# A change to a kernel

A Trainium2 kernel in Tile for eight cores. Each change is traced through the code before it is run; then its result is given, and at the end why.

## The inputs

From the reference program:

~~~python
kernel_name = 'mk_seq_preln_d1_jaxref_r8_2bed22'
~~~

The reference program's inputs, by name, type and shape, before any split over the cores:

~~~text
L0_attn_x: bfloat16 [2, 2048, 128]
L0_attn_in_proj_w: bfloat16 [128, 512]
L0_attn_conv_w: bfloat16 [256, 4]
L0_attn_conv_b: bfloat16 [256]
L0_attn_x_proj_w: bfloat16 [256, 40]
L0_attn_dt_proj_w: bfloat16 [8, 256]
L0_attn_dt_proj_b: bfloat16 [256]
L0_attn_A_log: bfloat16 [256, 16]
L0_attn_D: bfloat16 [256]
L0_attn_out_proj_w: bfloat16 [256, 128]
L0_attn_ln_g: bfloat16 [128]
L0_attn_ln_b: bfloat16 [128]
L0_ffn_centroids: bfloat16 [8, 128]
L0_ffn_gamma: bfloat16 [8, 128]
L0_ffn_beta: bfloat16 [8, 128]
L0_ffn_W1: bfloat16 [8, 512, 128]
L0_ffn_b1: bfloat16 [8, 512]
L0_ffn_W2: bfloat16 [8, 128, 512]
L0_ffn_b2: bfloat16 [8, 128]
~~~

## The kernel

This version passes the check below.

~~~python
from concourse import mybir
import concourse.bass as bass
F32 = mybir.dt.float32
BF = mybir.dt.bfloat16
U32 = mybir.dt.uint32
AF = mybir.ActivationFunctionType
OP = mybir.AluOpType
RG = [list(range(8))]
NCH = 4
TC = 512
TL = 64
PAD = 32
EPS = 1e-5
NEG = -1e30
DLY = 2
LOOK = 4
def input_shard_spec():
    return {
        "L0_attn_dt_proj_w": (None, "core_b"),
        "L0_attn_dt_proj_b": ("core_b",),
        "L0_attn_A_log": ("core_b", "hbm"),
        "L0_attn_D": ("core_b",),
    }
def kernel(tc, ins, outs):
    nc = tc.nc
    V, S, G, PE, SY = nc.vector, nc.scalar, nc.gpsimd, nc.tensor, nc.sync
    I = {k[3:]: v[tuple(slice(None) for _ in v.shape)] for k, v in ins.items()}
    out = outs[0][:, :, :]
    from contextlib import ExitStack
    with ExitStack() as st:
        P = st.enter_context(tc.sbuf_pool(name="const", bufs=1))
        W = st.enter_context(tc.sbuf_pool(name="work", bufs=2))
        DR = st.enter_context(tc.tile_pool(name="dr", bufs=1, space=bass.MemoryType.DRAM))
        PJ = st.enter_context(tc.psum_pool(name="pj", bufs=3))
        YP = st.enter_context(tc.psum_pool(name="yp", bufs=1))
        TR = st.enter_context(tc.psum_pool(name="tr", bufs=1))
        HP = st.enter_context(tc.psum_pool(name="hp", bufs=2))
        MO = st.enter_context(tc.psum_pool(name="mo", bufs=1))
        xb = P.tile([128, PAD + NCH * TC], BF, name="xb")
        wt = P.tile([128, 8, 1024], BF, name="wt")
        ys = P.tile([128, NCH, 8, TL], BF, name="ys")
        yr = P.tile([128, NCH, 8, TL], BF, name="yr")
        fs_ = P.tile([128, NCH, 128], BF, name="fs_")
        fin = P.tile([128, NCH, 8, 128], BF, name="fin")
        st.enter_context(tc.manual_schedule())
        cc = st.enter_context(tc.collective(replica_groups=RG, shared_outs=[xb[:, PAD:], wt[:], yr[:], fin[:]], sems=3 * NCH + 1))
        SX, SW, SYR, SF = cc.sems[0:NCH], cc.sems[NCH], cc.sems[NCH + 1:2 * NCH + 1], cc.sems[2 * NCH + 1:3 * NCH + 1]
        one = P.tile([128, 1], F32, name="one")
        G.memset(one[:], 1.0)
        idf = P.tile([128, 128], F32, name="idf")
        G.memset(idf[:], 1.0)
        G.affine_select(out=idf[:], in_=idf[:], compare_op=OP.is_equal, fill=0.0, base=0,
                        pattern=[[-1, 128]], channel_multiplier=1)
        nh = P.tile([128, 8], F32, name="nh")
        G.memset(nh[:], -0.5)
        iou = P.tile([128, 8], U32, name="iou")
        G.iota(iou[:], pattern=[[1, 8]], base=0, channel_multiplier=0)
        mb = P.tile([128, 8, 512], BF, name="mb")
        ohT = [P.tile([128, 128], BF, name=f"ohT{k}") for k in range(2)]
        nid = P.tile([8, 8], F32, name="nid")
        pidg = G.partition_id()
        gb = (pidg >> 1) & 1
        go = 1 - gb
        G.tensor_scalar(nid[:], idf[0:8, 0:8], 1.0, -NEG, OP.subtract, OP.mult)
        for t in ohT:
            G.memset(t[:], 0.0)
        G.memset(mb[:, 0:4, :], 0.0)
        x0 = P.tile([128, 2, 4, 128], BF, name="x0")
        xv0 = I["attn_x"].rearrange("b (c p k) d -> b c p k d", c=NCH, k=4)
        SY.dma_start(out=x0[:, 0], in_=xv0[0, 0])
        SY.dma_start(out=x0[:, 1], in_=xv0[1, 0])
        rowa = P.tile([6, 128], BF, name="rowa")
        rows = P.tile([24, 128], BF, name="rows")
        alog = P.tile([128, 8], BF, name="alog")
        cwb = P.tile([128, 2, 512], BF, name="cwb")
        dtw = P.tile([8, 128], BF, name="dtw")
        ip = P.tile([128, 2, 2, 128], BF, name="ip")
        wx = P.tile([128, 2, 40], BF, name="wx")
        S.dma_start(out=rowa[0:1, :], in_=I["attn_ln_g"].unsqueeze(0))
        S.dma_start(out=cwb[:].rearrange("p b f -> p (b f)"),
                    in_=I["attn_conv_w"].rearrange("d k -> (d k)").unsqueeze(0).broadcast_to((128, 1024)))
        S.dma_start(out=rowa[1:2, :], in_=I["attn_ln_b"].unsqueeze(0))
        S.dma_start(out=rowa[2:4, :], in_=I["attn_conv_b"].rearrange("(b d) -> b d", b=2))
        S.activation(one[:], one[:], AF.Sqrt)
        S.dma_start(out=rowa[4:5, :], in_=I["attn_dt_proj_b"].unsqueeze(0))
        S.dma_start(out=rowa[5:6, :], in_=I["attn_D"].unsqueeze(0))
        S.dma_start(out=dtw[:], in_=I["attn_dt_proj_w"][:, :])
        SY.dma_start(out=wx[:], in_=I["attn_x_proj_w"].rearrange("(b d) c -> d b c", b=2))
        SY.dma_start(out=ip[:].rearrange("p z b d -> p (z b d)"), in_=I["attn_in_proj_w"][:, :])
        pid = SY.partition_id()
        xt = P.tile([128, NCH, 128], BF, name="xt")
        xv = I["attn_x"].rearrange("b (c r t) d -> b r t c d", c=NCH, r=8)
        SY.dma_start(out=xt[0:64, :, :], in_=xv[0, bass.ds(pid, 1)].squeeze(0))
        SY.dma_start(out=xt[64:128, :, :], in_=xv[1, bass.ds(pid, 1)].squeeze(0))
        SY.dma_start(out=alog[:], in_=I["attn_A_log"][:, :])
        w1r = P.tile([128, 4, 128], BF, name="w1r")
        SY.dma_start(out=w1r[:], in_=I["ffn_W1"][bass.ds(pid, 1)].squeeze(0).rearrange("(k f) d -> f k d", k=4))
        w2r = P.tile([128, 512], BF, name="w2r")
        SY.dma_start(out=w2r[:], in_=I["ffn_W2"][bass.ds(pid, 1)].squeeze(0))
        b1t = P.tile([8, 512], BF, name="b1t")
        SY.dma_start(out=b1t[:], in_=I["ffn_b1"][:, :])
        SY.dma_start(out=rows[0:8, :], in_=I["ffn_gamma"][:, :])
        SY.dma_start(out=rows[8:16, :], in_=I["ffn_beta"][:, :])
        SY.dma_start(out=rows[16:24, :], in_=I["ffn_centroids"][:, :])
        wo = P.tile([128, 2, 128], BF, name="wo")
        SY.dma_start(out=wo[:], in_=I["attn_out_proj_w"].rearrange("(b d) m -> d b m", b=2))
        b2 = P.tile([128, 128], BF, name="b2")
        wrm = P.tile([128, 512], BF, name="wrm")
        V.memset(wrm[:], 0.0)
        V.memset(b2[:], 0.0)
        SY.dma_start(out=b2[0:8, :], in_=I["ffn_b2"][:, :])
        idb = P.tile([128, 128], BF, name="idb")
        sel = P.tile([16, 8, 128], BF, name="sel")
        avg = P.tile([128, 128], F32, name="avg")
        V.memset(xb[:, 0:PAD], 0.0)
        V.memset(avg[:], 1.0 / 128)
        V.tensor_copy(idb[:], idf[:])
        pidv = V.partition_id()
        va = (pidv >> 2) & 1
        vb = (pidv >> 1) & 1
        vo = 1 - vb
        vh = pidv & 1
        V.tensor_copy(sel[:], idb[0:16, 0:8].unsqueeze(2).broadcast_to((16, 8, 128)))
        def warm(k):
            for _ in range(k):
                w = PJ.tile([128, 512], F32, name="wps", tag="pj")
                PE.matmul(w[:], wrm[:, 0:128], wrm[:], start=True, stop=True)
        def lnstat(src, name):
            st6 = P.tile([128, 4, 6], F32, name="st" + name)
            mv = P.tile([128, 4, 2], F32, name="mv" + name)
            for c in range(4):
                V.bn_stats(st6[:, c, :], src[:, c, :])
            for c in range(4):
                V.bn_aggr(mv[:, c, :], st6[:, c, :])
            rs = P.tile([128, 2, 4], F32, name="rs" + name)
            V.tensor_scalar(rs[:, 0, :], mv[:, :, 1], 1.0 + EPS, EPS * EPS, OP.mult, OP.add)
            V.tensor_scalar(rs[:, 1, :], mv[:, :, 1], EPS, None, OP.add)
            return mv, rs
        warm(16)
        pa = P.tile([128, 6], F32, name="pa")
        pps0 = TR.tile([128, 6], BF, name="pps0", tag="tr")
        PE.transpose(pps0[:], rowa[:], idb[0:6, 0:6])
        xh = P.tile([128, 4, 128], F32, name="xh")
        x0o = x0[:, bass.ds(va, 1)].squeeze(1)
        mv0, rs0 = lnstat(x0o, "a")
        rq0 = P.tile([128, 2, 4], F32, name="rq0")
        S.activation(rq0[:], rs0[:], AF.Sqrt)
        am = P.tile([128, 8], F32, name="am")
        S.activation(am[:], alog[:], AF.Exp)
        S.activation(one[:], one[:], AF.Silu)
        wk = P.tile([128, 2, 4, 128], BF, name="wk")
        for j, v in ((0, gb), (1, go)):
            G.tensor_tensor(wk[:, j, :, :], ip[:, 0, bass.ds(v, 1), :].broadcast_to((128, 4, 128)),
                            cwb[:, bass.ds(v, 1), :].squeeze(1).rearrange("p (d k) -> p k d", k=4), OP.mult)
        wxx = P.tile([128, 2, 24], BF, name="wxx")
        for s, v in ((0, vb), (1, vo)):
            V.tensor_copy(wxx[:, s, 0:8], wx[:, bass.ds(v, 1), 0:8].squeeze(1))
            V.tensor_copy(wxx[:, s, 8:24].rearrange("p (s n) -> p s n", s=2),
                          wx[:, bass.ds(v, 1), 8:40].squeeze(1).rearrange("p (s h n) -> p s h n", s=2, h=2)[:, :, bass.ds(vh, 1), :].squeeze(2))
        wdT = P.tile([8, 2, 128], BF, name="wdT")
        wdp = HP.tile([8, 2, 128], BF, name="wdp", tag="hp")
        for s in range(2):
            PE.transpose(wdp[:, s, :], wxx[:, s, 0:8], idb[:])
        rr0 = P.tile([128, 2, 4], F32, name="rr0")
        V.reciprocal(rr0[:], rq0[:])
        tph = [PJ.tile([128, 2, 128], F32, name="tp", tag="pj") for _ in range(2)]
        for k in range(4):
            V.tensor_scalar(xh[:, k, :], x0o[:, k, :], mv0[:, k, 0:1], rr0[:, 0, k:k + 1], OP.subtract, OP.mult)
            PE.transpose(tph[k // 2][:, k % 2, :], xh[:, k, :], idf[:])
        V.tensor_copy(pa[:], pps0[:])
        LNG, LNB, DTB, DD = pa[:, 0:1], pa[:, 1:2], pa[:, 4:5], pa[:, 5:6]
        V.tensor_copy(wdT[:], wdp[:])
        xb0 = xb[:, PAD:PAD + TC].rearrange("p (t k) -> p k t", k=4)
        V.tensor_scalar(xb0[:, 0:2, :], tph[0][:], LNG, LNB, OP.mult, OP.add)
        S.activation(xb0[:, 2:4, :], tph[1][:], AF.Identity, scale=LNG, bias=LNB)
        CB = P.tile([128, 2], F32, name="cb")
        V.tensor_copy(CB[:, 0:1], pa[:, 2:4][:, bass.ds(vb, 1)])
        V.tensor_copy(CB[:, 1:2], pa[:, 2:4][:, bass.ds(vo, 1)])
        wdq = HP.tile([128, 2, 128], F32, name="wdq", tag="hp")
        for s in range(2):
            PE.matmul(wdq[:, s, :], wdT[:, s, :], dtw[:], start=True, stop=True)
        wd = P.tile([128, 2, 2, 128], BF, name="wd")
        V.tensor_copy(wd[:, 0], wdq[:])
        V.tensor_tensor(wd[:, 1], wdq[:], wd[:, 0], OP.subtract)
        mv, rsb = lnstat(xt, "b")
        rr = P.tile([128, 2, 4], F32, name="rr")
        G.tensor_tensor(rr[:].rearrange("p a c -> p (a c)"), rsb[:].rearrange("p a c -> p (a c)"), nh[:], OP.pow)
        G.memset(mb[:, 4:8, :], 0.0)
        def mbrow(*es):
            for e in es:
                G.tensor_scalar(mb[0:8, e, :], b1t[:], idf[0:8, e:e + 1], nid[:, e:e + 1], OP.mult, OP.add)
        mbrow(0, 1, 2)
        V.tensor_scalar(am[:], am[:], -1.0, None, OP.mult)
        wz = P.tile([128, 128], BF, name="wz")
        V.tensor_copy(wz[:], ip[:, 1, bass.ds(vb, 1), :].squeeze(1))
        xs = P.tile([128, NCH, 2, 4, TL], BF, name="xs")
        tpx = MO.tile([128, 3, 128], F32, name="tpx", tag="mop")
        def xn_prep():
            for c in range(1, NCH):
                V.tensor_scalar(xh[:, c, :], xt[:, c, :], mv[:, c, 0:1], rr[:, 0, c:c + 1], OP.subtract, OP.mult)
                PE.transpose(tpx[:, c - 1, :], xh[:, c, :], idf[:])
        def xn_send(c):
            src = tpx[:, c - 1, :].rearrange("p (a t) -> p a t", a=2).unsqueeze(2).broadcast_to((128, 2, 4, TL))
            V.tensor_scalar(xs[:, c], src, LNG, LNB, OP.mult, OP.add)
            dst = xb[:, PAD + c * TC:PAD + (c + 1) * TC].rearrange("p (r t) -> p r t", r=8)
            inc = cc.remote_dma_broadcast_einops(dst, xs[:, c].rearrange("p a x t -> p (a x) t"), remote_sem=SX[c],
                                                 rearrange="R p S f -> S p R f")
            cc.wait_inc(SX[c], inc, acquire=[xb[:, PAD + c * TC:PAD + (c + 1) * TC]])
        ddg = P.tile([128, 128], BF, name="ddg")
        dh = P.tile([128, 1], F32, name="dh")
        cen = P.tile([128, 8], F32, name="cen")
        pc = P.tile([128, 24], F32, name="pc")
        GAM, BET, CEN = pc[:, 0:8], pc[:, 8:16], pc[:, 16:24]
        def late_params():
            V.tensor_scalar(dh[:], DD, 0.5, None, OP.mult)
            V.tensor_scalar(ddg[:], idb[:], dh[:], None, OP.mult)
            pps = TR.tile([128, 24], BF, name="pps", tag="tr")
            PE.transpose(pps[:], rows[:], idb[0:24, 0:24])
            V.tensor_copy(pc[:], pps[:])
            cm = TR.tile([128, 8], F32, name="cm", tag="tr")
            PE.matmul(cm[:], avg[:], CEN, start=True, stop=True)
            V.tensor_tensor(cen[:], CEN, cm[:], OP.subtract)
        uo = P.tile([128, NCH, TC], BF, name="uo")
        ux = P.tile([128, NCH, TC], BF, name="ux")
        zs = P.tile([128, NCH, TC], F32, name="zs")
        dbc = P.tile([16, NCH, TC], BF, name="dbc")
        de = P.tile([128, NCH, TC], F32, name="de")
        du = P.tile([128, NCH, TC], BF, name="du")
        xv1 = P.tile([128, NCH, 128], F32, name="xv1")
        def conv(c, s):
            dst = (uo, ux)[s]
            ps = PJ.tile([128, TC], F32, name="ps", tag="pj")
            for k in range(4):
                o = PAD + c * TC - 3 + k
                PE.matmul(ps[:], wk[:, s, k, :], xb[:, o:o + TC], start=(k == 0), stop=(k == 3))
            S.activation(dst[:, c, :], ps[:], AF.Silu, bias=CB[:, s:s + 1])
        def zproj(c):
            ps = PJ.tile([128, TC], F32, name="ps", tag="pj")
            PE.matmul(ps[:], wz[:], xb[:, PAD + c * TC:PAD + (c + 1) * TC], start=True, stop=True)
            S.activation(zs[:, c, :], ps[:], AF.Silu)
        dps = {}
        def dtproj(c):
            ps = PJ.tile([128, TC], F32, name="psd", tag="pj")
            for i, (x, s, j) in enumerate(((uo, 0, 0), (uo, 0, 1), (ux, 1, 0), (ux, 1, 1))):
                PE.matmul(ps[:], wd[:, j, s, :], x[:, c, :], start=(i == 0), stop=(i == 3))
            dps[c] = ps
        xps = {}
        def xproj(c):
            ps = PJ.tile([16, TC], F32, name="psx", tag="pj")
            PE.matmul(ps[:], wxx[:, 0, 8:24], uo[:, c, :], start=True, stop=False)
            PE.matmul(ps[:], wxx[:, 1, 8:24], ux[:, c, :], start=False, stop=True)
            xps[c] = ps
            if c > 0:
                S.activation(dbc[:, c, :], ps[:], AF.Copy)
        def softplus(c):
            S.activation(de[:, c, :], dps[c][:], AF.Softplus, bias=DTB)
            (V if c <= 1 else G).tensor_tensor(du[:, c, :], de[:, c, :], uo[:, c, :], OP.mult)
        bc = {}
        scr = {}
        def bstore(c):
            scr[c] = DR.tile([16, TC], BF, name=f"scr{c}")
            SY.dma_start(out=scr[c][:], in_=dbc[:, c, :])
        def bload(c, *parts, after=None):
            for s in parts:
                bc[c, s] = W.tile([128, 4, TC], BF, name=f"bc{s}")
                ld = SY.dma_start(out=bc[c, s][:], in_=scr[c][s * 4:s * 4 + 4, :].unsqueeze(0).broadcast_to((128, 4, TC)))
                if after is not None:
                    tc.add_manual_dep(ld.ins, after.ins.name, mybir.DependencyInfo(mybir.DependencyClass.Sync, mybir.DependencyReason.DATA),
                                      reason="keeps the DMA queues free for the exchange")
        das, hh, yps = {}, {}, {}
        def expo(c, n):
            da = W.tile([128, TC], F32, name="da", bufs=8)
            S.activation(da[:], de[:, c, :], AF.Exp, scale=am[:, n:n + 1])
            das[c, n] = da
        bps = {}
        def bsel(n):
            bps[n] = HP.tile([128, TC], F32, name="bp", tag="hp")
            PE.matmul(bps[n][:], sel[:, n, :], dbc[:, 0, :], start=True, stop=True)
        dbs = {}
        def dbu(c, n):
            db = W.tile([128, TC], BF, name="db", bufs=4)
            V.tensor_tensor(db[:], du[:, c, :], bps[n][:] if c == 0 and n < 4 else bc[c, n // 4][:, n % 4, :], OP.mult)
            dbs[c, n] = db
        def scan(c, n):
            h = W.tile([128, TC], BF, name="h", bufs=12)
            q = W.tile([128, TC], BF, name="q", bufs=8)
            init = 0.0 if c == 0 else hh[c - 1, n][:, TC - 1:TC]
            si[c, n] = V.tensor_tensor_scan(h[:], das[c, n][:], dbs[c, n][:], init, OP.mult, OP.add)
            hh[c, n] = h
            G.tensor_tensor(q[:], h[:], bc[c, 2 + n // 4][:, n % 4, :], OP.mult)
            qs[c, n] = q
        qs, si = {}, {}
        def acc(i):
            c, n = i // 8, i % 8
            if n == 0:
                yps[c] = YP.tile([128, TC], F32, name="yp")
                PE.matmul(yps[c][:], ddg[:], uo[:, c, :], start=True, stop=False)
            PE.matmul(yps[c][:], idb[:], qs[c, n][:], start=False, stop=(n == 7))
        def yout(c):
            V.tensor_tensor(ys[:, c].rearrange("p s t -> p (s t)"), yps[c][:], zs[:, c, :], OP.mult)
            inc = cc.remote_dma_broadcast_einops(yr[:, c], ys[:, c], remote_sem=SYR[c], rearrange="R p S f -> S p R f")
            cc.wait_inc(SYR[c], inc, acquire=[yr[:, c]])
        m = {}
        def moe_steps(c):
            d = m[c] = {}
            t = lambda name, sh, dt=F32: d.setdefault(name, W.tile(sh, dt, name=name))
            def proj():
                d["po"] = TR.tile([128, 128], F32, name="po", tag="tr")
                for a in range(2):
                    for k in range(4):
                        PE.matmul(d["po"][a * 64:(a + 1) * 64, :], yr[:, c, 4 * a + k, :], wo[:, k // 2, :], start=(k == 0), stop=(k == 3))
                V.tensor_tensor(t("x1", [128, 128])[:], d["po"][:], xv1[:, c, :], OP.add)
                tp = TR.tile([128, 128], F32, name="tpf", tag="tr")
                PE.transpose(tp[:], d["x1"][:], idf[:])
                S.activation(t("xT", [128, 128])[:], tp[:], AF.Copy)
                d["sc"] = TR.tile([128, 8], F32, name="sc", tag="tr")
                PE.matmul(d["sc"][:], d["xT"][:], cen[:], start=True, stop=True)
            def stats():
                V.bn_stats(t("s6", [128, 6])[:], d["x1"][:])
            def aggr():
                V.bn_aggr(t("m2", [128, 2])[:], d["s6"][:])
            def var():
                r2, m2 = t("r2", [128, 2]), d["m2"]
                V.tensor_scalar(r2[:, 0:1], m2[:, 1:2], 1.0 + EPS, EPS * EPS, OP.mult, OP.add)
                V.tensor_scalar(r2[:, 1:2], m2[:, 1:2], EPS, None, OP.add)
                G.tensor_tensor(t("r3", [128, 2])[:], r2[:], nh[:, 0:2], OP.pow)
            def norm():
                x1, m2, r3 = d["x1"], d["m2"], d["r3"]
                V.tensor_scalar(t("f", [128, 128])[:], x1[:], m2[:, 0:1], r3[:, 1:2], OP.subtract, OP.mult)
                V.tensor_scalar(t("fb", [128, 128], BF)[:], x1[:], m2[:, 0:1], r3[:, 0:1], OP.subtract, OP.mult)
                fbp = PJ.tile([128, 128], BF, name="fbp", tag="pj")
                PE.transpose(fbp[:], d["fb"][:], idb[:])
                S.activation(t("fbT", [128, 128], BF)[:], fbp[:], AF.Copy)
                t("he", [128, 8, 128], BF)
            def affine(*es):
                for e in es:
                    k = (2, 2, 0, (0, 1, 1, 2)[e % 4])[c]
                    if k == 0:
                        S.activation(d["he"][:, e, :], d["fbT"][:], AF.Identity, scale=GAM[:, e:e + 1], bias=BET[:, e:e + 1])
                    else:
                        (V, G)[k - 1].tensor_scalar(d["he"][:, e, :], d["fbT"][:], GAM[:, e:e + 1], BET[:, e:e + 1], OP.mult, OP.add)
            def resid():
                V.tensor_tensor(d["x1"][:], d["x1"][:], d["f"][:], OP.add)
            def top():
                V.tensor_copy(t("scs", [128, 8])[:], d["sc"][:])
                V.max(t("mx", [128, 8])[:], d["scs"][:])
            def gate():
                V.tensor_scalar(t("al", [128, 1])[:], d["mx"][:, 0:1], d["r3"][:, 1:2], None, OP.mult)
                S.activation(d["al"][:], d["al"][:], AF.Exp, scale=-1.0)
            def topi():
                V.max_index(t("ix", [128, 8], U32)[:], d["mx"][:], d["scs"][:])
            def onehot():
                V.tensor_tensor(t("oh", [128, 8], BF)[:], iou[:], d["ix"][:, 0:1].broadcast_to((128, 8)), OP.is_equal)
                ohp = PJ.tile([8, 128], BF, name="ohp", tag="pj")
                PE.transpose(ohp[:], d["oh"][:], idb[:])
                S.activation(ohT[c % 2][0:8, :], ohp[:], AF.Copy)
                t("hd", [128, 32, 128], BF)
            def gate0():
                V.tensor_scalar(d["al"][:], d["al"][:], 1.0, None, OP.add)
            def gate1():
                V.reciprocal(d["al"][:], d["al"][:])
            e = lambda *ks: (lambda: [m5(c, k) for k in ks])
            if c == NCH - 1:
                for f in (proj, stats, top, aggr, topi, var, onehot, norm, lambda: affine(*range(8)), resid, gate, gate0, gate1):
                    f()
                return {0: [e(k) for k in range(9)] + [lambda: m6(c)]}
            h = lambda *ks: (lambda: affine(*ks))
            return {6: [proj], 7: [stats], 8: [aggr], 9: [var, top], 10: [topi], 11: [norm], 12: [onehot, h(0, 1)], 13: [resid], 14: [gate, h(2, 3)],
                    16: [e(0), h(4, 5)], 17: [e(1)], 18: [gate0, e(2), h(6, 7)], 19: [gate1, e(3)], 20: [e(4)], 21: [e(5)], 22: [e(6)],
                    23: [e(7)], 24: [e(8)], 25: [lambda: m6(c)]}
        def m5(c, e):
            d = m[c]
            if e < 8:
                hp = HP.tile([128, 4, 128], F32, name="hp", tag="hp")
                for k in range(4):
                    PE.matmul(hp[:, k, :], wt[:, e, k * 128:(k + 1) * 128], d["he"][:, e, :], start=True, stop=False)
                    PE.matmul(hp[:, k, :], mb[:, e, k * 128:(k + 1) * 128], ohT[c % 2][:], start=False, stop=True)
                S.activation(d["hd"][:, e * 4:e * 4 + 4, :], hp[:], AF.Relu)
            if e == 0:
                d["mo"] = MO.tile([128, 128], F32, name="mop", tag="mop")
                PE.matmul(d["mo"][:], ohT[c % 2][:], b2[:], start=True, stop=False)
            else:
                for j in range(4 * (e - 1), 4 * e):
                    PE.matmul(d["mo"][:], d["hd"][:, j, :], wt[:, e - 1, 512 + (j % 4) * 128:512 + (j % 4 + 1) * 128],
                              start=False, stop=(j == 31))
        ov = out.rearrange("b (c r t) d -> c b t r d", c=NCH, r=8)
        def m6(c):
            d = m[c]
            V.scalar_tensor_tensor(fs_[:, c, :], d["mo"][:], d["al"][:], d["x1"][:], OP.mult, OP.add)
            inc = cc.remote_dma_broadcast_einops(fin[:, c], fs_[:, c], remote_sem=SF[c], repeat="R p f -> S p R f")
            cc.wait_inc(SF[c], inc, acquire=[fin[:, c]])
            for b in range(2):
                (SY, S)[b if c == NCH - 1 else 0].dma_start(out=ov[c, b], in_=fin[b * 64:(b + 1) * 64, c])
        wn = P.tile([128, 1024], BF, name="wn")
        def weights():
            for j, src in ((0, [w1r[:, k, :] for k in range(4)]), (1, [w2r[:, k * 128:(k + 1) * 128] for k in range(4)])):
                t1 = TR.tile([128, 512], BF, name="t1", tag="tr")
                for k in range(4):
                    PE.transpose(t1[:, k * 128:(k + 1) * 128], src[k], idb[:])
                V.tensor_copy(wn[:, j * 512:(j + 1) * 512], t1[:])
        def weights_send():
            inc = cc.remote_dma_broadcast_einops(wt[:], wn[:], remote_sem=SW, repeat="R p f -> S p R f")
            cc.wait_inc(SW, inc, acquire=[wt[:]])
        def xres(c):
            V.tensor_scalar(xv1[:, c, :], xt[:, c, :], mv[:, c, 0:1], rr[:, 1, c:c + 1], OP.subtract, OP.mult)
            G.tensor_tensor(xv1[:, c, :], xv1[:, c, :], xt[:, c, :], OP.add)
        conv(0, 0)
        conv(0, 1)
        S.activation(one[:], one[:], AF.Softplus)
        dtproj(0)
        xn_prep()
        xproj(0)
        xn_send(1)
        V.tensor_copy(dbc[:, 0, :], xps[0][:])
        bstore(0)
        bload(0, 2, 1)
        bsel(0)
        bsel(1)
        softplus(0)
        dbu(0, 0)
        for n in range(8):
            expo(0, n)
        block = [lambda: (bsel(2), conv(1, 0)), lambda: (bsel(3), conv(1, 1), zproj(0)),
                 lambda: (conv(2, 0), xproj(1), bstore(1)), lambda: (bload(0, 3), bload(1, 0, 2, 1, 3), conv(2, 1), zproj(1)),
                 lambda: (conv(3, 0), conv(3, 1)), lambda: (zproj(2), zproj(3)),
                 lambda: (dtproj(1), softplus(1), dtproj(2), softplus(2)),
                 lambda: (dtproj(3), softplus(3), [expo(1, k) for k in range(LOOK)])]
        order = {4: (0,), 5: (1, 2), 6: (3, 4), 7: (5,)}
        steps = {}
        def moe(slot):
            for p in range(NCH):
                if p in steps:
                    for f in steps[p].get(slot - 16 * (p + 1), ()):
                        f()
        for c in range(NCH):
            if c > 0:
                steps[c - 1] = moe_steps(c - 1)
            for n in range(8):
                i = c * 8 + n
                last = c == 0 and n == 7
                if i + 1 < NCH * 8 and not last:
                    dbu((i + 1) // 8, (i + 1) % 8)
                moe(2 * i)
                if i == 0:
                    scan(c, n)
                    xn_send(2)
                    xn_send(3)
                    mbrow(3, 4)
                else:
                    scan(c, n)
                if i == 1:
                    weights()
                    weights_send()
                    late_params()
                    mbrow(5, 6, 7)
                if c == 0:
                    block[n]()
                    for k in order.get(n, ()):
                        acc(k)
                    if n >= 4:
                        xres(n - 4)
                else:
                    acc(i - DLY)
                    if i + LOOK < NCH * 8:
                        expo((i + LOOK) // 8, (i + LOOK) % 8)
                    if n == 1:
                        yout(c - 1)
                    if n == 2 and c < 3:
                        xproj(c + 1)
                        bstore(c + 1)
                    if 3 <= n < 7 and c + 1 < NCH:
                        bload(c + 1, (0, 2, 1, 3)[n - 3], after=si[c, n])
                if last:
                    dbu(1, 0)
                moe(2 * i + 1)
        for i in range(NCH * 8 - DLY, NCH * 8):
            acc(i)
        yout(NCH - 1)
        for i in range(2 * NCH * 8, 2 * NCH * 8 + 10):
            moe(i)
        for f in moe_steps(NCH - 1)[0]:
            f()
~~~

## The check

Each version is built for the chip and then run in the instruction-level simulator with its race detector on. The run must end, and the outputs must be finite and agree with the reference within bounds. A version can fail by a data race, a semaphore race, a deadlock, NaN or inf, wrong values, a read of memory that it has not written, or a refusal by the build. The simulator fills memory that was never written with NaN and refuses most reads of bytes that still belong to an earlier tile. Tile gives a tile its slot at its first write; tiles of one tag take their slots in the order in which the code first writes them, while other ready work may be reordered; a deadlock over slots is found when the kernel is built.

## Change 1, to the kernel above

~~~diff
--- before.py
+++ after.py
@@ -82,11 +82,11 @@
         S.dma_start(out=rowa[1:2, :], in_=I["attn_ln_b"].unsqueeze(0))
         S.dma_start(out=rowa[2:4, :], in_=I["attn_conv_b"].rearrange("(b d) -> b d", b=2))
         S.activation(one[:], one[:], AF.Sqrt)
-        S.dma_start(out=rowa[4:5, :], in_=I["attn_dt_proj_b"].unsqueeze(0))
-        S.dma_start(out=rowa[5:6, :], in_=I["attn_D"].unsqueeze(0))
-        S.dma_start(out=dtw[:], in_=I["attn_dt_proj_w"][:, :])
         SY.dma_start(out=wx[:], in_=I["attn_x_proj_w"].rearrange("(b d) c -> d b c", b=2))
         SY.dma_start(out=ip[:].rearrange("p z b d -> p (z b d)"), in_=I["attn_in_proj_w"][:, :])
+        SY.dma_start(out=rowa[4:5, :], in_=I["attn_dt_proj_b"].unsqueeze(0))
+        SY.dma_start(out=rowa[5:6, :], in_=I["attn_D"].unsqueeze(0))
+        SY.dma_start(out=dtw[:], in_=I["attn_dt_proj_w"][:, :])
         pid = SY.partition_id()
         xt = P.tile([128, NCH, 128], BF, name="xt")
         xv = I["attn_x"].rearrange("b (c r t) d -> b r t c d", c=NCH, r=8)
@@ -147,7 +147,6 @@
         S.activation(rq0[:], rs0[:], AF.Sqrt)
         am = P.tile([128, 8], F32, name="am")
         S.activation(am[:], alog[:], AF.Exp)
-        S.activation(one[:], one[:], AF.Silu)
         wk = P.tile([128, 2, 4, 128], BF, name="wk")
         for j, v in ((0, gb), (1, go)):
             G.tensor_tensor(wk[:, j, :, :], ip[:, 0, bass.ds(v, 1), :].broadcast_to((128, 4, 128)),
@@ -173,6 +172,7 @@
         xb0 = xb[:, PAD:PAD + TC].rearrange("p (t k) -> p k t", k=4)
         V.tensor_scalar(xb0[:, 0:2, :], tph[0][:], LNG, LNB, OP.mult, OP.add)
         S.activation(xb0[:, 2:4, :], tph[1][:], AF.Identity, scale=LNG, bias=LNB)
+        S.activation(one[:], one[:], AF.Silu)
         CB = P.tile([128, 2], F32, name="cb")
         V.tensor_copy(CB[:, 0:1], pa[:, 2:4][:, bass.ds(vb, 1)])
         V.tensor_copy(CB[:, 1:2], pa[:, 2:4][:, bass.ds(vo, 1)])
@@ -211,9 +211,10 @@
         cen = P.tile([128, 8], F32, name="cen")
         pc = P.tile([128, 24], F32, name="pc")
         GAM, BET, CEN = pc[:, 0:8], pc[:, 8:16], pc[:, 16:24]
-        def late_params():
+        def diag():
             V.tensor_scalar(dh[:], DD, 0.5, None, OP.mult)
             V.tensor_scalar(ddg[:], idb[:], dh[:], None, OP.mult)
+        def late_params():
             pps = TR.tile([128, 24], BF, name="pps", tag="tr")
             PE.transpose(pps[:], rows[:], idb[0:24, 0:24])
             V.tensor_copy(pc[:], pps[:])
@@ -250,8 +251,10 @@
             PE.matmul(ps[:], wxx[:, 0, 8:24], uo[:, c, :], start=True, stop=False)
             PE.matmul(ps[:], wxx[:, 1, 8:24], ux[:, c, :], start=False, stop=True)
             xps[c] = ps
-            if c > 0:
+            if c > 1:
                 S.activation(dbc[:, c, :], ps[:], AF.Copy)
+        def xcopy(c):
+            V.tensor_copy(dbc[:, c, :], xps[c][:])
         def softplus(c):
             S.activation(de[:, c, :], dps[c][:], AF.Softplus, bias=DTB)
             (V if c <= 1 else G).tensor_tensor(du[:, c, :], de[:, c, :], uo[:, c, :], OP.mult)
@@ -420,9 +423,9 @@
         dbu(0, 0)
         for n in range(8):
             expo(0, n)
-        block = [lambda: (bsel(2), conv(1, 0)), lambda: (bsel(3), conv(1, 1), zproj(0)),
-                 lambda: (conv(2, 0), xproj(1), bstore(1)), lambda: (bload(0, 3), bload(1, 0, 2, 1, 3), conv(2, 1), zproj(1)),
-                 lambda: (conv(3, 0), conv(3, 1)), lambda: (zproj(2), zproj(3)),
+        block = [lambda: (bsel(2), bsel(3), conv(1, 0), conv(1, 1), zproj(0)), lambda: conv(2, 0),
+                 lambda: (conv(2, 1), zproj(1)), lambda: (weights(), bload(0, 3), weights_send(), xproj(1), conv(3, 0), conv(3, 1)),
+                 lambda: (xcopy(1), bstore(1), bload(1, 0, 2, 1, 3)), lambda: (zproj(2), zproj(3), late_params()),
                  lambda: (dtproj(1), softplus(1), dtproj(2), softplus(2)),
                  lambda: (dtproj(3), softplus(3), [expo(1, k) for k in range(LOOK)])]
         order = {4: (0,), 5: (1, 2), 6: (3, 4), 7: (5,)}
@@ -445,13 +448,11 @@
                     scan(c, n)
                     xn_send(2)
                     xn_send(3)
+                    diag()
                     mbrow(3, 4)
                 else:
                     scan(c, n)
                 if i == 1:
-                    weights()
-                    weights_send()
-                    late_params()
                     mbrow(5, 6, 7)
                 if c == 0:
                     block[n]()
~~~

### Trace

1. Hunks in order.
 - Loads: `rowa[4:5]`, `rowa[5:6]` and `dtw` move from the S queue to the SY queue, after `wx` and `ip`.
 - The dummy `S.activation(one[:], one[:], AF.Silu)` moves below the `xb0[:, 2:4, :]` activation.
 - `late_params` is split: `diag` writes `dh` and `ddg`; the rest keeps `pps`, `cm` (tag "tr"), `pc`, `cen`.
 - `xproj`: the S copy into `dbc` now happens only for c > 1, and a new `xcopy(c)` does it on V.
 - `block` is reordered: `bsel(3)`, `conv(1,1)` and `zproj(0)` move to trip 0. `weights`, `bload(0,3)`, `weights_send` and `xproj(1)` are in trip 3; `xcopy(1)`, `bstore(1)` and `bload(1,...)` in trip 4; `late_params` in trip 5. Tags touched: "pj" (3), "hp" (2), "tr" (1), bc0 to bc3 (2 each); semaphore `SW`.
 - The loop calls `diag()` at i = 0 and drops the three calls at i = 1.

2. Loads. `rowa` has six rows. Rows 0 to 3 are still loaded on S, and rows 4 and 5 now on SY, into disjoint partitions. The first reader is `PE.transpose(pps0[:], rowa[:], idb[0:6, 0:6])`, which names all of `rowa`, so its dependency covers every load, whichever queue issued it. `dtw` is first read by the `wdq` matmuls. Both are traced after the loads. These are plain copies without a cast, legal on SP as on ACT. No SY instruction before them waits for something that needs `rowa`. This closes.

3. Dummy Silu. `one` is memset to 1, then goes through Sqrt, Silu and Softplus in place on S. The order of these is unchanged. No output reads `one`. The Trainium skill ("ScalarE: Activation LUTs") says a table load is placed before every activation that needs one, so moving the dummy changes time and not values. The moved line touches no operand of `xb0`.

4. `diag` and its readers. `ddg` is first read in `acc(0)`: `PE.matmul(yps[c][:], ddg[:], uo[:, c, :], start=True, stop=False)`, reached by `order[4]` at i = 4. `diag()` runs at i = 0. It reads `DD`, which is `pa[:, 5:6]`, written by `V.tensor_copy(pa[:], pps0[:])`, and `idb`, written early. Both writes exist before the read.

5. `pc` and `cen` now come at i = 5. Who reads them first? `cen` is read in `proj` of chunk 0: slot 16 + 6 = 22, so i = 11. `GAM` is read by `affine(0, 1)` at slot 28, i = 14. Both follow i = 5, and `xres` reads neither. `rows` was loaded by SY in the preamble. This closes.

6. Tag "tr", one slot. First writes in order: `pps0`, `t1`, `t1` (i = 3), `pps`, `cm` (i = 5), then `po` (i = 11). Each is drained by a V instruction written before the next first write: `pa`, `wn` first half, `wn` second half, `pc`, `cen`. No other "tr" tile falls between. The slot passes on without a cycle.

7. Tag "hp", two slots. Could two `bsel` in trip 0 be one too many? Order: `wdp`, `wdq`, bp0, bp1, bp2, bp3. bp2 takes the slot that bp0 leaves after `dbu(0, 0)`, written before the loop. bp3 takes the slot that bp1 leaves after `dbu(0, 1)`, which the trip i = 0 calls through `dbu((i + 1) // 8, (i + 1) % 8)` before `block[0]`. PE waits for V here, while V's `dbu(0, 1)` needs only `du` and bp1, already issued. bp2 is read at i = 1 and bp3 at i = 2. The next "hp" tile is in `m5`, slot 32. This closes.

8. Tag "pj", three slots. After `xproj(0)`, which V drains by `V.tensor_copy(dbc[:, 0, :], xps[0][:])`, the order is conv(1,0), conv(1,1), zproj(0), conv(2,0), conv(2,1), zproj(1), xproj(1), conv(3,0), conv(3,1), zproj(2), zproj(3), then dtproj(1) onwards. All but xproj(1) are drained by S right after their matmuls. The xproj(1) tile now lives until `xcopy(1)` in trip 4. Between them only conv(3,0) and conv(3,1) take slots, which makes three tiles. zproj(2) in trip 5 is written after `xcopy(1)`, so the release precedes the demand.

9. Can V reach `xcopy(1)` without that slot? V must pass `scan(0, 4)` and `dbu(0, 5)`. These need `das[0, 4]` (its expo is traced before the loop, within eight `da` buffers) and `bc[0, 1]`, loaded by `bload(0, 2, 1)`. Neither waits for zproj(2). No cycle.

10. Chunk 1 of `dbc`. `xproj(1)` reads `uo[:, 1]` and `ux[:, 1]`, written by conv(1,*) in trip 0. `xcopy(1)` writes `dbc[:, 1, :]`, then `bstore(1)` reads it within the same lambda. The V copy takes one fp32 PSUM input and writes bf16 SBUF, legal by the Trainium skill's "PSUM — Partial Sum Buffer". Chunks 2 and 3 call `xproj(c + 1)` with argument 2 or 3, so `if c > 1` still copies them on S. Is anything called twice or left out? No: only chunk 1 goes through `xcopy`.

11. Broadcast tiles. `bc[0, 3]` is first needed by the G multiply in `scan(0, 4)`, i = 4; `bload(0, 3)` is in trip 3. `bc[1, 0]` is first needed by `dbu(1, 0)` at the end of i = 7, and `bc[1, 2]` by `scan(1, 0)`; their loads are in trip 4. The dictionary keys exist in time. With two buffers per tag, chunk 1 takes the second slot of bc1 to bc3 and needs no release. Chunk 2 waits on chunk 0 readers, as its loads come in c = 1.

12. SY order in trips 3 and 4: `bload(0, 3)`, `bstore(1)`, four loads. `bstore(1)` waits for V at `xcopy(1)`; from SY, V before that point needs only earlier loads. G's multiply for n = 4 needs `bload(0, 3)`, earlier on SY. No loop between queues.

13. Weight exchange. `wn` is written by `weights()` from `w1r` and `w2r` and then read by `weights_send`. Sends stay in the order X1, X2, X3, W, Y0, since `yout(0)` comes at i = 9. `SW` has a single send and a single `cc.wait_inc(SW, inc, acquire=[wt[:]])`, so no other increment can meet that wait. `wt` has no local writer and its first reader is `m5` at slot 32, after the acquire.

14. Cross-core waits. The weights transposes now stand on PE behind conv(2,*), which waits for `SX[1]` and `SX[2]`. Every core issues X1 before the loop and X2, X3 at i = 0, and the data they send come from `tpx`, `mv`, `rr` and `pa`, all local. So each core reaches its W send without any peer's W. Where the wait is placed is inside `cc`, not printed; even if it blocks the issuing engine, peers reach their send through local work and the X sends.

15. PSUM banks: 3 + 1 + 1 + 2 + 1 = 8, unchanged. No new SBUF tile appears.

16. Weighing. Each moved read has its producer earlier in the text, each slot handover has an earlier release, and arithmetic is the same save that V instead of S rounds chunk 1 of `dbc`, as V already does for chunk 0. The riskiest new access is the long-lived xproj(1) tile in "pj"; `lambda: (xcopy(1), bstore(1), ...)` in trip 4, ahead of zproj(2) in trip 5, closes it. The forecast is a pass, with residual doubt about the unprinted placement of the collective waits.

Verdict before the run: it passes the check (chance of passing: 90 in 100).

### Result

The version passed the check.

## Why change 1 passed

A near version read memory that it had not written, or went out of bounds:

~~~text
concourse.bass_interp.WorkerFailure: Worker process crashed during simulation: 1 (exit code 1), 2 (exit code 1), 3 (exit code 1), 4 (exit code 1), 5 (exit code 1), 6 (exit code 1), 7 (exit code 1), 8 (exit code 1)
Worker 1 raised RuntimeError: Attempt to read data for sbuf tensor ddg_313 (id: 57) accessed memory that's uninitialized
(The other workers' errors are in this exception's `raised`, and on stderr.)
~~~

From that version to this one:

~~~diff
--- before.py
+++ after.py
@@ -212,7 +212,8 @@
         pc = P.tile([128, 24], F32, name="pc")
         GAM, BET, CEN = pc[:, 0:8], pc[:, 8:16], pc[:, 16:24]
-        def late_params():
+        def diag():
             V.tensor_scalar(dh[:], DD, 0.5, None, OP.mult)
             V.tensor_scalar(ddg[:], idb[:], dh[:], None, OP.mult)
+        def late_params():
             pps = TR.tile([128, 24], BF, name="pps", tag="tr")
             PE.transpose(pps[:], rows[:], idb[0:24, 0:24])
@@ -448,4 +449,5 @@
                     xn_send(2)
                     xn_send(3)
+                    diag()
                     mbrow(3, 4)
                 else:
~~~

The change could most easily have broken at `ddg`. Its first reader is `PE.matmul(yps[c][:], ddg[:], uo[:, c, :], start=True, stop=False)` in `acc(0)`. `order` is `{4: (0,), ...}`, so `acc(0)` is traced at i = 4, after `block[4]()`. The change moves `late_params()` from i = 1 to `block[5]`, which is traced at i = 5. Only the split keeps the write first: `diag()` writes `dh` and `ddg` at i = 0.

The near version differs in exactly that. It kept the two `V.tensor_scalar` lines inside `late_params()` and had no `diag()` call, so `ddg` was read at i = 4 and first written at i = 5. The workers failed, and the one message printed in full names `ddg_313` as uninitialized. Tile orders a read after writes already traced, and a later write cannot supply it. This rests on the code's order and the message.

Before the change, `late_params()` at i = 1 protected the read. What stayed in `late_params()` has later readers: `cen` at i = 11 and `GAM` at i = 14. The near version on a chip is not run.

The `xcopy(1)` path also holds: V drains the `xproj(1)` tile in trip 4, before `zproj(2)` asks for a "pj" slot in trip 5.

The trace in hindsight. The forecast was right. Step 4 decided it: the `ddg` write at i = 0 precedes the read at i = 4. Step 16 ranked the `xproj(1)` tile as riskiest; the near run broke at `ddg` instead.

Step 11 is too wide in "Chunk 2 waits on chunk 0 readers": that holds for bc1 to bc3. `bc[0, 0]` is never loaded, because `dbu` uses `bps` for c = 0, n < 4, so chunk 2 takes the second bc0 slot without waiting.

Step 14 left open "Where the wait is placed is inside `cc`, not printed". The default `cc.wait_inc` itself holds no engine; this core's later accesses to the acquired buffers wait. Its conclusion stands, and the passing run agrees. The recounts in steps 5, 7, 8 and 15 are correct.

To carry over. When a parameter-setup function is moved later in a traced loop, find the first traced reader of every tile it writes, including readers reached through a schedule table such as `order`, and split out the writes needed earlier.
